# A change to a kernel

A Trainium2 kernel in raw Bass. Each change is traced through the code before it is run; then its result is given, and at the end why.

## The inputs

From the reference program:

~~~python
kernel_name = 'mk_seq_postln_d1_jaxref_r4_90f761'
_drawn_inputs = setup_inputs
def setup_inputs(seed: int=0):
    np.random.seed(seed)
    _w = jnp.asarray
    def _L0_attn_setup():
        import jax, jax.numpy as jnp
        import numpy as np
        NUM_HEADS = 16
        ATT_WINDOW = 128
        GLOBAL_SIZE = 64
        key = jax.random.key(seed)
        ks = jax.random.split(key, 10)
        B, S, HID = (1, 512, 256)
        w = lambda k: jax.random.normal(k, (HID, HID), jnp.float32) * 0.02
        b = lambda k: jax.random.normal(k, (HID,), jnp.float32) * 0.02
        return {'x': jax.random.normal(ks[0], (B, S, HID), jnp.float32), 'wq': w(ks[1]), 'bq': b(ks[2]), 'wk': w(ks[3]), 'bk': b(ks[4]), 'wv': w(ks[5]), 'bv': b(ks[6]), 'wo': w(ks[7]), 'bo': b(ks[8])}
    _L0_attn_in = _L0_attn_setup()
    def _L0_ffn_setup():
        import jax, jax.numpy as jnp
        import numpy as np
        B, T, D, E, H = (8, 512, 256, 8, 64)
        LN_EPS = 1e-05
        key = jax.random.key(seed)
        ks = jax.random.split(key, 4)
        return {'x': jax.random.normal(ks[0], (B, T, D), dtype=jnp.float32), 'Wg': jax.random.normal(ks[1], (E, D), dtype=jnp.float32) * 0.02, 'ln_scale': jnp.ones((E, D), dtype=jnp.float32), 'ln_bias': jnp.zeros((E, D), dtype=jnp.float32), 'W1': jax.random.normal(ks[2], (E, D, H), dtype=jnp.float32) * 0.02, 'b1': jnp.zeros((E, H), dtype=jnp.float32), 'W2': jax.random.normal(ks[3], (E, H, D), dtype=jnp.float32) * 0.02, 'b2': jnp.zeros((E, D), dtype=jnp.float32)}
    _L0_ffn_in = _L0_ffn_setup()
    _d = {'L0_attn_x': _L0_attn_in['x'], 'L0_attn_wq': _L0_attn_in['wq'], 'L0_attn_bq': _L0_attn_in['bq'], 'L0_attn_wk': _L0_attn_in['wk'], 'L0_attn_bk': _L0_attn_in['bk'], 'L0_attn_wv': _L0_attn_in['wv'], 'L0_attn_bv': _L0_attn_in['bv'], 'L0_attn_wo': _L0_attn_in['wo'], 'L0_attn_bo': _L0_attn_in['bo'], 'L0_ffn_Wg': _L0_ffn_in['Wg'], 'L0_ffn_ln_scale': _L0_ffn_in['ln_scale'], 'L0_ffn_ln_bias': _L0_ffn_in['ln_bias'], 'L0_ffn_W1': _L0_ffn_in['W1'], 'L0_ffn_b1': _L0_ffn_in['b1'], 'L0_ffn_W2': _L0_ffn_in['W2'], 'L0_ffn_b2': _L0_ffn_in['b2']}
    _x0 = _d['L0_attn_x']
    _d['L0_attn_x'] = jax.random.normal(jax.random.fold_in(jax.random.key(seed), 1), (2, 2048, 256), dtype=_x0.dtype)
    del _x0
    return _d
def setup_inputs(seed=0):
    import zlib
    import numpy as np
    out = dict(_drawn_inputs(seed))
    spreads = {'L0_ffn_ln_scale': (1.0, 0.6),
     'L0_ffn_ln_bias': (0.0, 2.0),
     'L0_ffn_b1': (0.0, 0.8),
     'L0_ffn_b2': (0.0, 0.1)}
    factors = {'L0_attn_wq': 8.0,
     'L0_attn_bq': 8.0,
     'L0_attn_wk': 8.0,
     'L0_attn_bk': 40.745,
     'L0_attn_wv': 8.0,
     'L0_attn_bv': 4.929,
     'L0_attn_wo': 5.678,
     'L0_attn_bo': 5.328}
    for name, (base, spread) in spreads.items():
        noise = np.random.default_rng([zlib.crc32(name.encode()), seed]).standard_normal(out[name].shape)
        drawn = base * np.exp(spread * noise) if base else spread * noise
        out[name] = jnp.asarray(drawn.astype(out[name].dtype))
    for name, factor in factors.items():
        out[name] = (out[name] * factor).astype(out[name].dtype)
    return out
~~~

## The kernel

This version passes the check below. Parts that the changes do not touch are left out, as marked.

~~~python
import concourse.bass as bass
from concourse import mybir
from contextlib import ExitStack
def windowed_attention_then_top1_experts(
    nc: bass.Bass,
    x_dram: bass.AP,
    wq_dram: bass.AP,
    bq_dram: bass.AP,
    wk_dram: bass.AP,
    bk_dram: bass.AP,
    wv_dram: bass.AP,
    bv_dram: bass.AP,
    wo_dram: bass.AP,
    bo_dram: bass.AP,
    wg_dram: bass.AP,
    ln_scale_dram: bass.AP,
    ln_bias_dram: bass.AP,
    w1_dram: bass.AP,
    b1_dram: bass.AP,
    w2_dram: bass.AP,
    b2_dram: bass.AP,
    out_dram: bass.AP,
):
    fp32 = mybir.dt.float32
    bf16 = mybir.dt.bfloat16
    i32 = mybir.dt.int32
    ALU = mybir.AluOpType
    ACT = mybir.ActivationFunctionType
    AX = mybir.AxisListType
    P = 128
    B, S, HID = x_dram.shape
    HEADS = 16
    DH = HID // HEADS
    WINDOW = 128
    GLOBALS = 64
    STRIDE = S // GLOBALS
    GPW = WINDOW // STRIDE
    NW = B * S // WINDOW
    WPB = S // WINDOW
    KC = HID // P
    UNITS = 4
    HPU = HEADS // UNITS
    VP = 32
    VA = DH + 1
    NV = HEADS * VA
    EXW = NV + HEADS
    SCALE = float(DH) ** -0.5
    CUT = -1.0e30
    EXPERTS, _, EH = w1_dram.shape
    FC = EXPERTS * EH // P
    EPC = P // EH
    EPS = 1e-5
    TG = 4
    NG = NW // TG
    NVEC = 3 * EXPERTS + 3
    GT = TG * P
    RSQRT_SEED = float(0x5F3759DF)
    NEWTON = 3
    NEWTON_STEPS = 2 + 4 * NEWTON
    ctx = ExitStack()
    with ctx:
        def sb(name, shape, dt=fp32):
            return ctx.enter_context(nc.sbuf_tensor(name, shape, dt))
        def sem(name):
            return ctx.enter_context(nc.semaphore(name))
        rows = sb("rows", [P, NW * HID])
# ... lines 67 to 73 left out
        ident_b = sb("ident_b", [P, P], bf16)
# ... lines 75 to 119 left out
        residual = sb("residual_t", [P, 2, HID])
        bn6 = sb("bn6", [P, TG, 6])
        mean_var = sb("mean_var", [P, 2, 2])
        stats = sb("stats_t", [P, NW * 2])
        rs1 = sb("rs1", [P, NW])
        var1 = sb("var1", [P, NW])
        rs2 = sb("rs2", [P, NW])
        nt = sb("newton_t", [P, NW])
        ny = sb("newton_y", [P, NW])
        nx = sb("newton_x", [P, NW])
# ... lines 130 to 134 left out
        w1s = sb("w1s", [P, KC, EXPERTS * EH])
# ... lines 136 to 144 left out
        rank = sb("rank", [P, EXPERTS])
        rank_i = sb("rank_i", [P, EXPERTS], i32)
        xh = pg[:, 0:2, :].rearrange("p u (t n) -> p (u t) n", t=TG // 2)
        xhT = xsum[:, 0, :].rearrange("p (b c n) -> p b c n", b=2, c=KC)
        zmax = sb("zmax", [P, 2, TG])
        hit = sb("hit", [P, TG, EXPERTS])
        onehot = sb("onehot", [P, TG, 3, EXPERTS], bf16)
        ohT = sb("ohT", [3 * EXPERTS, 2, GT], bf16)
        hT = xsum[:, 1, :].rearrange("p (f n) -> p f n", f=FC)
        hm = table[:, 0:4096].rearrange("p (b f n) -> p b f n", b=2, f=FC)
        ysum = table[:, 4096:6144].rearrange("p (b t n) -> p b t n", b=2, t=TG)
        ystat = sb("ystat", [P, 2, TG, 2])
        yrs = sb("yrs", [P, 3, TG])
        yout = table[:, 6144:8192].rearrange("p (b t n) -> p b t n", b=2, t=TG)
        scratch = nc.dram_tensor("global_sums", (P, EXW), fp32, kind="Internal").ap()
        ps = ctx.enter_context(nc.psum_tensor("ps", [P, 8, 512], fp32))
        ps_score = [ps[:, 0, :], ps[:, 1, :]]
        ps_dT = [ps[:, 2, :], ps[:, 3, :]]
# ... lines 163 to 166 left out
        def quad(u):
            return slice(32 * u, 32 * u + 32)
# ... lines 169 to 178 left out
        def row(ap, w, width):
            return ap[:, bass.ds(w * width, width)]
        def need(eng, s, count):
            if not isinstance(count, int) or count > 0:
                eng.wait_ge(s, count)
# ... lines 184 to 250 left out
        residual_ready = sem("residual_ready")
        bn_ready = sem("bn_ready")
        stats_ready = sem("stats_ready")
        moments_ready = sem("moments_ready")
        kept = [sem("kept0"), sem("kept1")]
        ln_step = sem("ln_step")
        xh_ready = sem("xh_ready")
        x1_ready = sem("x1_ready")
        xhT_in_psum = sem("xhT_in_psum")
        xhT_ready = sem("xhT_ready")
        z_in_psum = sem("z_in_psum")
        route_step = sem("route_step")
        onehot_ready = sem("onehot_ready")
        ohT_in_psum = sem("ohT_in_psum")
        ohT_ready = sem("ohT_ready")
        h_in_psum = sem("h_in_psum")
        mask_in_psum = sem("mask_in_psum")
        h_ready = sem("h_ready")
        hm_ready = sem("hm_ready")
        y_in_psum = sem("y_in_psum")
        ysum_ready = sem("ysum_ready")
        ybn_ready = sem("ybn_ready")
        ystat_ready = sem("ystat_ready")
        y_newton = sem("y_newton")
        yout_ready = sem("yout_ready")
        stored = [sem("stored0"), sem("stored1")]
        WQ, WK, WV, WO = range(4)
        x_w = x_dram.rearrange("b (w p) d -> p (b w) d", p=P)
        block = ctx.enter_context(nc.Block())
        LOOP_A = (3, NW - 1)
        def attention_steps(eng, step):
            for t in range(-1, LOOP_A[0]):
                step(t, t % 2)
            with eng.Fori(LOOP_A[0], LOOP_A[1] - 1, 2) as t:
                for k in range(2):
                    step(t + k, (LOOP_A[0] + k) % 2, steady=True)
            for t in range(LOOP_A[1], NW + 2):
                step(t, t % 2)
        def live(w, steady):
            return steady or 0 <= w < NW
        LOOP_B = (2, NG - 2)
        def expert_steps(eng, step):
            for n in range(-1, LOOP_B[0]):
                step(n, n % 2)
            with eng.Fori(LOOP_B[0], LOOP_B[1] - 1, 2) as n:
                for k in range(2):
                    step(n + k, (LOOP_B[0] + k) % 2, steady=True)
            for n in range(LOOP_B[1], NG + 1):
                step(n, n % 2)
        def live_group(n, steady):
            return steady or 0 <= n < NG
        @block.sync
        def _(sp):
            sp.dma_start(xg[:], x_dram.rearrange("b (g s) d -> (b g) s d", s=STRIDE)[:, 0, :]).then_inc(ld_xg, 16)
            for i, w in enumerate((wq_dram, wk_dram, wv_dram, wo_dram)):
                sp.dma_start(w_raw[:, i, :, :], w.rearrange("(c p) n -> p c n", p=P)).then_inc(ld_w, 16)
            x_t = x_w
            rows_v = rows[:].rearrange("p (w d) -> p w d", d=HID)
            for i in range(8):
                k = NW // 8
                sp.dma_start(rows_v[:, i * k:(i + 1) * k, :], x_t[:, i * k:(i + 1) * k, :]).then_inc(ld_x[i], 16)
            for c in range(KC):
                sp.dma_start(w1[:, c, :, :], w1_dram[:, c * P:(c + 1) * P, :].rearrange("e p h -> p e h")).then_inc(ld_w1, 16)
            sp.dma_start(w2[:], w2_dram.rearrange("(c e) h d -> (e h) c d", e=EPC)).then_inc(ld_w2, 16)
            sp.wait_ge(g_rows_ready, 2)
            sp.dma_start(scratch, g_row[:]).then_inc(g_stored, 16)
            sp.wait_ge(g_stored, 16)
            sp.wait_ge(table_zero, 1)
            sp.dma_start(table[0:P:STRIDE, :].rearrange("a (w c) -> a w c", c=EXW),
                         scratch.rearrange("(w a) c -> a w c", a=GPW)).then_inc(table_ready, 16)
            def step(t, p, steady=False):
                if live(t + 1, steady):
                    need(sp, xT_in_psum, t)
                    sp.dma_start(xs[:, 1 - p, :], x_w[:, bass.ds(t + 1, 1), :]).then_inc(xs_ready[1 - p], 16)
                if live(t - 3, steady):
                    sp.wait_ge(residual_ready, t - 2)
                    sp.dma_start(row(rows, t - 3, HID), residual[:, 1 - p, :]).then_inc(kept[1 - p], 16)
            attention_steps(sp, step)
            sp.wait_ge(residual_ready, NW)
            sp.dma_start(row(rows, NW - 1, HID), residual[:, (NW - 1) % 2, :]).then_inc(kept[(NW - 1) % 2], 16)
            def step(n, p, steady=False):
                if live_group(n - 1, steady):
                    sp.wait_ge(yout_ready, n)
                    out_t = out_dram.rearrange("b (w p) d -> p (b w) d", p=P)
                    sp.dma_start(out_t[:, bass.ds((n - 1) * TG, TG), :], yout[:, 1 - p, :, :]).then_inc(stored[1 - p], 16)
            expert_steps(sp, step)
            for p in range(2):
                sp.wait_ge(stored[p], 16 * (NG // 2))
        @block.gpsimd
        def _(pool):
            pool.memset(ident[:], 0.0).then_inc(pool_const, 1)
            pool.memset(ident_b[:], 0.0).then_inc(pool_const, 1)
            pool.memset(pick[:], 0.0).then_inc(pool_const, 1)
            pool.wait_ge(pool_const, 3)
# ... lines 345 to 374 left out
            def step(t, p, steady=False):
                nxt, cur, prev, pp = (live(t + k, steady) for k in (1, 0, -1, -2))
                def cut(u):
                    pool.wait_ge(shifted_ready, 4 * t + u + 1)
                    part = shifted[:, u, :].rearrange("p (h j) -> p h j", j=P)[:, :, 0:P:STRIDE]
                    pool.tensor_tensor(part, part, cut_cols[:], ALU.add).then_inc(cut_ready, 1)
                if cur:
                    cut(0)
                if prev:
                    pool.wait_ge(rest_ready, t)
                    pool.wait_ge(e_ready, t)
                    e = e_val[:, 1 - p, :]
                    r = wide(rest[:, 1 - p, :])
                    pool.tensor_tensor(r, r, e[:, 0:HEADS].unsqueeze(2).broadcast_to([P, HEADS, VA]),
                                       ALU.mult).then_inc(rest_step, 1)
                    pool.tensor_tensor(wide(gl[:]), wide(table[:, bass.ds((t - 1) * EXW, NV)]),
                                       e[:, HEADS:2 * HEADS].unsqueeze(2).broadcast_to([P, HEADS, VA]),
                                       ALU.mult).then_inc(rest_step, 1)
                    pool.wait_ge(rest_step, 3 * t - 1)
                    pool.tensor_tensor(rest[:, 1 - p, :], rest[:, 1 - p, :], gl[:], ALU.add).then_inc(rest_step, 1)
                if cur:
                    cut(1)
                if cur:
                    cut(2)
                if pp:
                    need(pool, residual_ready, t - 3)
                    pool.tensor_tensor(biased[:, p, :], row(rows, t - 2, HID), out_bias[:], ALU.add).then_inc(biased_ready, 1)
                if cur:
                    cut(3)
                    need(pool, e_ready, t - 1)
                    pool.wait_ge(guard_ready, 4 * t + 4)
                    pool.tensor_tensor(e_arg[:, p, 0:HEADS], zeros16[:], guard[:, p, :], ALU.subtract)
                    pool.tensor_tensor(e_arg[:, p, HEADS:2 * HEADS], table[:, bass.ds(t * EXW + NV, HEADS)],
                                       guard[:, p, :], ALU.subtract).then_inc(e_arg_ready, 1)
                if prev:
                    need(pool, aT_in_psum, t - 2)
                    pool.wait_ge(rden_ready, t)
                    pool.tensor_tensor(attn[:, 1 - p, :].rearrange("p (h e) -> p h e", e=DH),
                                       wide(num[:, 1 - p, :])[:, :, 0:DH],
                                       rden[:, 1 - p, :].unsqueeze(2).broadcast_to([P, HEADS, DH]),
                                       ALU.mult).then_inc(attn_ready, 1)
            attention_steps(pool, step)
        @block.scalar
        def _(act):
            act.dma_start(bo_wide[:], bo_dram.rearrange("(a n) -> a n", a=1).broadcast_to([P, HID])).then_inc(ld_bo, 16)
            for i, src in enumerate((wg_dram, ln_scale_dram, ln_bias_dram)):
                act.dma_start(vec_rows[EXPERTS * i:EXPERTS * (i + 1), :], src).then_inc(ld_gate, 16)
# ... lines 422 to 451 left out
            def step(t, p, steady=False):
                nxt, cur, prev, pp = (live(t + k, steady) for k in (1, 0, -1, -2))
                def exp(w, u):
                    g = 4 * w + u
                    need(act, pv_in_psum, g - 3)
                    act.wait_ge(dT_in_psum, g + 1)
                    act.activation(probs[:, u, :], ps_dT[u % 2], ACT.Exp).then_inc(probs_ready, 1)
                if prev:
                    exp(t - 1, 2)
                    need(act, rest_step, 3 * (t - 2))
                    act.wait_ge(e_arg_ready, t)
                    act.activation(e_val[:, 1 - p, :], e_arg[:, 1 - p, :], ACT.Exp).then_inc(e_ready, 1)
                if nxt:
                    need(act, kv_in_psum, t)
                    act.wait_ge(xT_in_psum, t + 2)
                    copy(xT[:, 1 - p, :, :].rearrange("p c n -> p (c n)"), ps_xq[:, 0:HID]).then_inc(xT_ready, 1)
                if prev:
                    exp(t - 1, 3)
                if pp:
                    need(act, o_in_psum, t - 3)
                    act.wait_ge(aT_in_psum, t - 1)
                    copy(aT[:, p, :, :].rearrange("p c n -> p (c n)"), ps_rao[:, 0:HID]).then_inc(aT_ready, 1)
                if nxt:
                    need(act, scores_in_psum, 4 * t)
                    act.wait_ge(kv_in_psum, t + 2)
                    for c in range(KC):
                        last = act.activation(kT[:, 1 - p, c, :], ps_kv[:, c * P:(c + 1) * P], ACT.Identity,
                                              bias=bk_col[:, c:c + 1])
                    last.then_inc(k_ready, 1)
                if cur:
                    exp(t, 0)
                if prev:
                    need(act, sums_in_psum, t - 1)
                    act.wait_ge(pv_in_psum, 4 * t)
                    copy(pvT[:], ps_pv).then_inc(pvT_ready, 1)
                if nxt:
                    need(act, pv_in_psum, 4 * t)
                    copy(padded(va[:, 1 - p, :])[:, :, 0:DH],
                         ps_kv[:, HID:2 * HID].rearrange("p (h e) -> p h e", e=DH)).then_inc(v_ready, 1)
                if cur:
                    exp(t, 1)
            attention_steps(act, step)
            def step(n, p, steady=False):
                nxt, cur, prev = (live_group(n + k, steady) for k in (1, 0, -1))
                def evacuate(pair):
                    act.wait_ge(xhT_in_psum, 2 * (n + 1) + pair + 1)
                    need(act, h_in_psum, 4 * n)
                    act.activation(xhT[:, 1 - p, :, pair * 2 * P:(pair + 1) * 2 * P].rearrange("p c (t n) -> p t c n", t=2),
                                   ps[:, 6, :].rearrange("p (t c n) -> p t c n", t=2, c=KC), ACT.Copy).then_inc(xhT_ready, 1)
                for c in range(FC):
                    if nxt and c >= 2:
                        evacuate(c - 2)
                    if cur:
                        need(act, hm_ready, 4 * n + c - 3)
                        act.wait_ge(h_in_psum, 4 * n + c + 1)
                        act.activation(hT[:, c, :], ps[:, c % 2, :], ACT.Gelu, bias=b1s[:, c:c + 1]).then_inc(h_ready, 1)
                if nxt:
                    act.wait_ge(ohT_in_psum, n + 2)
                    act.activation(ohT[:, 1 - p, :], ps[0:3 * EXPERTS, 7, 64:64 + GT // 2].bitcast(bf16), ACT.Copy).then_inc(ohT_ready, 1)
            act.wait_ge(ffn_w_ready, 1)
            expert_steps(act, step)
        @block.vector
        def _(dve):
            count = [0]
            def link(ins):
                count[0] += 1
                ins.then_inc(dve_const, 1)
                dve.wait_ge(dve_const, count[0])
            dve.wait_ge(pool_const, 13)
# ... lines 521 to 602 left out
            def step(t, p, steady=False):
# ... lines 604 to 614 left out
                def shift(u):
                    need(dve, dT_in_psum, 4 * t + u - 3)
                    dve.wait_ge(guard_ready, 4 * t + u + 1)
                    dve.tensor_tensor(keys(shifted[:, u, :]), keys(ps_score[u % 2]),
                                      by_head(guard[:, p, :])[:, u].unsqueeze(3).broadcast_to([P, KC, 2, P]),
                                      ALU.subtract).then_inc(shifted_ready, 1)
                def queries(c):
                    dve.wait_ge(q_in_psum, t + 2)
                    return dve.scalar_tensor_tensor(qm[:, 1 - p, c, :, :],
                                                    ps_xq[:, HID + c * P:HID + (c + 1) * P].unsqueeze(1).broadcast_to([P, 2, P]),
                                                    bq_col[:, c:c + 1], q_scale[:], ALU.add, ALU.mult)
                if cur:
                    reduce(0)
                    need(dve, num_ready, t - 1)
                    dve.wait_ge(r_in_psum, t + 1)
                    dve.tensor_tensor(rest[:, p, :], ps_rao[:, 0:NV], v_all[:, bass.ds(t // WPB * NV, NV)],
                                      ALU.add).then_inc(rest_ready, 1)
                    bound(0)
                if cur:
# ... lines 634 to 674 left out
                if pp:
                    dve.bn_aggr(mean_var[:, p, :], bn6[:, 0, :]).then_inc(stats_ready, 1)
                if prev:
                    if pp:
                        dve.wait_ge(stats_ready, t - 1)
                    dve.wait_ge(num_ready, t)
                    dve.reciprocal(rden[:, 1 - p, :], wide(num[:, 1 - p, :])[:, :, DH]).then_inc(rden_ready, 1)
                elif pp:
                    dve.wait_ge(stats_ready, t - 1)
                if pp:
                    dve.tensor_copy(row(stats, t - 2, 2), mean_var[:, p, :]).then_inc(moments_ready, 1)
            attention_steps(dve, step)
            def rsqrt(x, y, t, signal, start):
                k = [0]
                def link(ins):
                    k[0] += 1
                    ins.then_inc(signal, 1)
                    dve.wait_ge(signal, start + k[0])
                link(dve.tensor_scalar(t.bitcast(i32), x.bitcast(i32), 1, None, ALU.logical_shift_right))
                link(dve.tensor_scalar(y.bitcast(i32), t.bitcast(i32), -1.0, RSQRT_SEED, ALU.mult, ALU.add))
                for _ in range(NEWTON):
                    link(dve.tensor_tensor(t, y, y, ALU.mult))
                    link(dve.tensor_tensor(t, t, x, ALU.mult))
                    link(dve.tensor_scalar(t, t, -0.5, 1.5, ALU.mult, ALU.add))
                    link(dve.tensor_tensor(y, y, t, ALU.mult))
                return start + k[0]
            dve.wait_ge(moments_ready, NW)
            for k in kept:
                dve.wait_ge(k, 16 * (NW // 2))
            var = stats[:].rearrange("p (w s) -> p w s", s=2)[:, :, 1]
            done = [0]
            def ln_link(ins):
                done[0] += 1
                ins.then_inc(ln_step, 1)
                dve.wait_ge(ln_step, done[0])
            ln_link(dve.tensor_scalar(nx[:], var, EPS, None, ALU.add))
            done[0] = rsqrt(nx[:], rs1[:], nt[:], ln_step, done[0])
            ln_link(dve.tensor_tensor(var1[:], rs1[:], rs1[:], ALU.mult))
            ln_link(dve.tensor_tensor(var1[:], var1[:], var, ALU.mult))
            ln_link(dve.tensor_scalar(var1[:], var1[:], EPS, None, ALU.add))
            done[0] = rsqrt(var1[:], rs2[:], nt[:], ln_step, done[0])
            ln_link(dve.tensor_tensor(rs2[:], rs1[:], rs2[:], ALU.mult))
            def step(n, p, steady=False):
                nxt, cur, prev = (live_group(n + k, steady) for k in (1, 0, -1))
                def normalise(j):
                    w = TG * (n + 1) + j
                    need(dve, xhT_in_psum, 2 * (n + 1) - 2 + j // 2 + 1)
                    dve.tensor_scalar(xh[:, j, :], row(rows, w, HID), stats[:, bass.ds(2 * w, 1)], rs2[:, bass.ds(w, 1)],
                                      ALU.subtract, ALU.mult).then_inc(xh_ready, 1)
                    dve.tensor_scalar(row(rows, w, HID), row(rows, w, HID), stats[:, bass.ds(2 * w, 1)], rs1[:, bass.ds(w, 1)],
                                      ALU.subtract, ALU.mult).then_inc(x1_ready, 1)
                def finish(j):
                    w = TG * (n - 1) + j
                    dve.wait_ge(y_in_psum, w + 1)
                    dve.wait_ge(x1_ready, w + 1)
                    dve.tensor_tensor(ysum[:, 1 - p, j, :], ps[:, 4 + j % 2, 0:HID], row(rows, w, HID), ALU.add).then_inc(ysum_ready, 1)
                    dve.wait_ge(ysum_ready, w + 1)
                    dve.bn_stats(bn6[:, j, :], ysum[:, 1 - p, j, :]).then_inc(ybn_ready, 1)
                for c in range(FC):
                    if nxt and c < 2:
                        normalise(2 * c)
                        normalise(2 * c + 1)
                    if cur:
                        dve.wait_ge(h_ready, 4 * n + c + 1)
                        dve.wait_ge(mask_in_psum, 4 * n + c + 1)
                        need(dve, y_in_psum, 4 * (n - 1))
                        dve.tensor_tensor(hm[:, p, c, :], ps[:, 2 + c % 2, :], hT[:, c, :], ALU.mult).then_inc(hm_ready, 1)
                    if nxt and c == FC - 1:
                        z = ps[:, 7, 0:TG * EXPERTS].rearrange("p (t e) -> p t e", e=EXPERTS)
                        r = 4 * (n + 1)
                        dve.wait_ge(z_in_psum, n + 2)
                        dve.tensor_reduce(zmax[:, 0, :], z, op=ALU.max, axis=AX.X).then_inc(route_step, 1)
                        dve.wait_ge(route_step, r + 1)
                        dve.tensor_tensor(hit[:], z, zmax[:, 0, :].unsqueeze(2).broadcast_to([P, TG, EXPERTS]), ALU.is_equal).then_inc(route_step, 1)
                        dve.wait_ge(route_step, r + 2)
                        dve.tensor_tensor(hit[:], hit[:], rank[:].unsqueeze(1).broadcast_to([P, TG, EXPERTS]), ALU.mult).then_inc(route_step, 1)
                        dve.wait_ge(route_step, r + 3)
                        dve.tensor_reduce(zmax[:, 1, :], hit[:], op=ALU.max, axis=AX.X).then_inc(route_step, 1)
                        dve.wait_ge(route_step, r + 4)
                        dve.tensor_tensor(onehot[:], hit[:].unsqueeze(2).broadcast_to([P, TG, 3, EXPERTS]),
                                          zmax[:, 1, :].unsqueeze(2).unsqueeze(2).broadcast_to([P, TG, 3, EXPERTS]),
                                          ALU.is_equal).then_inc(onehot_ready, 1)
                    if prev:
                        finish(c)
                if prev:
                    dve.wait_ge(ybn_ready, 4 * n)
                    dve.memset(yrs[:, 0, :], EPS)
                    for j in range(TG):
                        last = dve.bn_aggr(ystat[:, 1 - p, j, :], bn6[:, j, :])
                    last.then_inc(ystat_ready, 1)
                    k = (n - 1) * (NEWTON_STEPS + 1)
                    dve.wait_ge(ystat_ready, n)
                    dve.tensor_tensor(yrs[:, 0, :], ystat[:, 1 - p, :, 1], yrs[:, 0, :], ALU.add).then_inc(y_newton, 1)
                    dve.wait_ge(y_newton, k + 1)
                    rsqrt(yrs[:, 0, :], yrs[:, 1, :], yrs[:, 2, :], y_newton, k + 1)
                    need(dve, stored[1 - p], 16 * ((n - 1) // 2))
                    for j in range(TG):
                        last = dve.tensor_scalar(yout[:, 1 - p, j, :], ysum[:, 1 - p, j, :], ystat[:, 1 - p, j, 0:1],
                                                 yrs[:, 1, j:j + 1], ALU.subtract, ALU.mult)
                    last.then_inc(yout_ready, 1)
            expert_steps(dve, step)
        @block.tensor
        def _(pe):
            mm = nc.tensor.matmul
            def product(out, lhsT, rhs):
                for c in range(KC):
                    last = mm(out, lhsT(c), rhs(c), start=(c == 0), stop=(c == KC - 1))
                return last
# ... lines 783 to 928 left out
            pe.wait_ge(ffn_w_ready, 1)
            pe.wait_ge(residual_ready, NW)
            pe.wait_ge(ld_w2, 16)
            def step(n, p, steady=False):
                nxt, cur, prev = (live_group(n + k, steady) for k in (1, 0, -1))
                for c in range(FC):
                    if cur:
                        if c == 0:
                            pe.wait_ge(xhT_ready, 2 * n + 2)
                            pe.wait_ge(ohT_ready, n + 1)
                        need(pe, hm_ready, 4 * n + c - 1)
                        mm(ps[:, 2 + c % 2, :], pick[:, c, :], ohT[:, p, :], start=True, stop=True).then_inc(mask_in_psum, 1)
                        need(pe, h_ready, 4 * n + c - 1)
                        product(ps[:, c % 2, :], lambda k: w1s[:, k, c * P:(c + 1) * P], lambda k: xhT[:, p, k, :]).then_inc(h_in_psum, 1)
                    if nxt and c < 2:
                        g = 2 * (n + 1) + c
                        need(pe, xhT_ready, g)
                        pe.wait_ge(xh_ready, 2 * g + 2)
                        for j in range(2):
                            for k in range(KC):
                                last = nc.tensor.transpose(ps[:, 6, (j * KC + k) * P:(j * KC + k + 1) * P],
                                                           xh[:, 2 * c + j, k * P:(k + 1) * P], ident[:])
                        last.then_inc(xhT_in_psum, 1)
                    if nxt and c == 2:
                        pe.wait_ge(xhT_ready, 2 * n + 4)
                        need(pe, ohT_ready, n + 1)
                        for j in range(TG):
                            last = product(ps[:, 7, j * EXPERTS:(j + 1) * EXPERTS],
                                           lambda k: xhT[:, 1 - p, k, j * P:(j + 1) * P], lambda k: vecT[:, k, 0:EXPERTS])
                        last.then_inc(z_in_psum, 1)
                    if prev:
                        w = TG * (n - 1) + c
# ... lines 961 to 964 left out
                        for f in range(FC):
                            mm(y, hm[:, 1 - p, f, c * P:(c + 1) * P], w2[:, f, :], start=(f == 0), stop=False)
                        mm(y, ohT[:, 1 - p, c * P:(c + 1) * P], b2_stack[:], start=False, stop=True).then_inc(y_in_psum, 1)
                if nxt:
                    pe.wait_ge(onehot_ready, n + 2)
                    for j in range(TG):
                        last = nc.tensor.transpose(ps[0:3 * EXPERTS, 7, 64 + j * P // 2:64 + (j + 1) * P // 2].bitcast(bf16),
                                                   onehot[:, j, :, :].rearrange("p r e -> p (r e)"), ident_b[:])
                    last.then_inc(ohT_in_psum, 1)
            expert_steps(pe, step)
_INS = ['L0_attn_x', 'L0_attn_wq', 'L0_attn_bq', 'L0_attn_wk', 'L0_attn_bk', 'L0_attn_wv', 'L0_attn_bv',
        'L0_attn_wo', 'L0_attn_bo', 'L0_ffn_Wg', 'L0_ffn_ln_scale', 'L0_ffn_ln_bias', 'L0_ffn_W1', 'L0_ffn_b1',
        'L0_ffn_W2', 'L0_ffn_b2']
_OUTS = [((2, 2048, 256), 'float32')]
def kernel(**inputs):
# ... lines 980 to 985 left out
    for name in _INS:
        a = _np.ascontiguousarray(inputs[name])
        arrays[f"in_{name}_dram"] = a
        args.append(nc.dram_tensor(f"in_{name}_dram", a.shape, _mybir.dt.from_np(a.dtype), kind="ExternalInput").ap())
    for i, (shape, dtype) in enumerate(_OUTS):
        dt = _mybir.dt.from_np(_np.dtype(dtype))
        args.append(nc.dram_tensor(f"out_{i}_dram", shape, dt, kind="ExternalOutput").ap())
# ... lines 993 to 997 left out
~~~

## The check

Each version is built for the chip and then run in the instruction-level simulator with its race detector on. The run must end, and the outputs must be finite and agree with the reference within bounds. A version can fail by a data race, a semaphore race, a deadlock, NaN or inf, wrong values, a read of memory that it has not written, or a refusal by the build. The simulator fills memory that was never written with NaN and refuses most reads of bytes that still belong to an earlier tile.

## Change 1, to the kernel above

~~~diff
--- before.py
+++ after.py
@@ -154,8 +154,10 @@
         hm = table[:, 0:4096].rearrange("p (b f n) -> p b f n", b=2, f=FC)
         ysum = table[:, 4096:6144].rearrange("p (b t n) -> p b t n", b=2, t=TG)
         ystat = sb("ystat", [P, 2, TG, 2])
-        yrs = sb("yrs", [P, 3, TG])
+        yrs = sb("yrs", [P, 2, TG])
         yout = table[:, 6144:8192].rearrange("p (b t n) -> p b t n", b=2, t=TG)
+        yvar = sb("yvar", [P, TG])
+        ytmp = sb("ytmp", [P, TG])
         scratch = nc.dram_tensor("global_sums", (P, EXW), fp32, kind="Internal").ap()
         ps = ctx.enter_context(nc.psum_tensor("ps", [P, 8, 512], fp32))
         ps_score = [ps[:, 0, :], ps[:, 1, :]]
@@ -252,10 +254,11 @@
         bn_ready = sem("bn_ready")
         stats_ready = sem("stats_ready")
         moments_ready = sem("moments_ready")
+        centred = sem("centred")
         kept = [sem("kept0"), sem("kept1")]
         ln_step = sem("ln_step")
+        ln_ready = sem("ln_ready")
         xh_ready = sem("xh_ready")
-        x1_ready = sem("x1_ready")
         xhT_in_psum = sem("xhT_in_psum")
         xhT_ready = sem("xhT_ready")
         z_in_psum = sem("z_in_psum")
@@ -272,12 +275,15 @@
         ybn_ready = sem("ybn_ready")
         ystat_ready = sem("ystat_ready")
         y_newton = sem("y_newton")
+        yrs_ready = sem("yrs_ready")
+        y_centred = sem("y_centred")
         yout_ready = sem("yout_ready")
         stored = [sem("stored0"), sem("stored1")]
         WQ, WK, WV, WO = range(4)
         x_w = x_dram.rearrange("b (w p) d -> p (b w) d", p=P)
         block = ctx.enter_context(nc.Block())
         LOOP_A = (3, NW - 1)
+        EARLY = NW - TG
         def attention_steps(eng, step):
             for t in range(-1, LOOP_A[0]):
                 step(t, t % 2)
@@ -295,7 +301,7 @@
             with eng.Fori(LOOP_B[0], LOOP_B[1] - 1, 2) as n:
                 for k in range(2):
                     step(n + k, (LOOP_B[0] + k) % 2, steady=True)
-            for n in range(LOOP_B[1], NG + 1):
+            for n in range(LOOP_B[1], NG + 2):
                 step(n, n % 2)
         def live_group(n, steady):
             return steady or 0 <= n < NG
@@ -323,16 +329,16 @@
                     need(sp, xT_in_psum, t)
                     sp.dma_start(xs[:, 1 - p, :], x_w[:, bass.ds(t + 1, 1), :]).then_inc(xs_ready[1 - p], 16)
                 if live(t - 3, steady):
-                    sp.wait_ge(residual_ready, t - 2)
+                    sp.wait_ge(centred, t - 2)
                     sp.dma_start(row(rows, t - 3, HID), residual[:, 1 - p, :]).then_inc(kept[1 - p], 16)
             attention_steps(sp, step)
-            sp.wait_ge(residual_ready, NW)
+            sp.wait_ge(centred, NW)
             sp.dma_start(row(rows, NW - 1, HID), residual[:, (NW - 1) % 2, :]).then_inc(kept[(NW - 1) % 2], 16)
             def step(n, p, steady=False):
-                if live_group(n - 1, steady):
-                    sp.wait_ge(yout_ready, n)
+                if live_group(n - 2, steady):
+                    sp.wait_ge(yout_ready, n - 1)
                     out_t = out_dram.rearrange("b (w p) d -> p (b w) d", p=P)
-                    sp.dma_start(out_t[:, bass.ds((n - 1) * TG, TG), :], yout[:, 1 - p, :, :]).then_inc(stored[1 - p], 16)
+                    sp.dma_start(out_t[:, bass.ds((n - 2) * TG, TG), :], yout[:, p, :, :]).then_inc(stored[p], 16)
             expert_steps(sp, step)
             for p in range(2):
                 sp.wait_ge(stored[p], 16 * (NG // 2))
@@ -399,6 +405,10 @@
                 if pp:
                     need(pool, residual_ready, t - 3)
                     pool.tensor_tensor(biased[:, p, :], row(rows, t - 2, HID), out_bias[:], ALU.add).then_inc(biased_ready, 1)
+                if live(t - 3, steady):
+                    pool.wait_ge(stats_ready, t - 2)
+                    pool.tensor_tensor(residual[:, 1 - p, :], residual[:, 1 - p, :],
+                                       mean_var[:, 1 - p, 0:1].broadcast_to([P, HID]), ALU.subtract).then_inc(centred, 1)
                 if cur:
                     cut(3)
                     need(pool, e_ready, t - 1)
@@ -414,6 +424,24 @@
                                        rden[:, 1 - p, :].unsqueeze(2).broadcast_to([P, HEADS, DH]),
                                        ALU.mult).then_inc(attn_ready, 1)
             attention_steps(pool, step)
+            pool.wait_ge(stats_ready, NW)
+            last = (NW - 1) % 2
+            pool.tensor_tensor(residual[:, last, :], residual[:, last, :],
+                               mean_var[:, last, 0:1].broadcast_to([P, HID]), ALU.subtract).then_inc(centred, 1)
+            def normalise(m, p):
+                part = ysum[:, p, :, :]
+                need(pool, stored[p], 16 * (m // 2))
+                pool.wait_ge(ystat_ready, m + 1)
+                pool.tensor_tensor(yout[:, p, :, :], part, ystat[:, p, :, 0:1].broadcast_to([P, TG, HID]),
+                                   ALU.subtract).then_inc(y_centred, 1)
+                pool.wait_ge(y_centred, m + 1)
+                pool.wait_ge(yrs_ready, m + 1)
+                pool.tensor_tensor(yout[:, p, :, :], yout[:, p, :, :],
+                                   yrs[:, p, :].unsqueeze(2).broadcast_to([P, TG, HID]), ALU.mult).then_inc(yout_ready, 1)
+            def step(n, p, steady=False):
+                if live_group(n - 2, steady):
+                    normalise(n - 2, p)
+            expert_steps(pool, step)
         @block.scalar
         def _(act):
             act.dma_start(bo_wide[:], bo_dram.rearrange("(a n) -> a n", a=1).broadcast_to([P, HID])).then_inc(ld_bo, 16)
@@ -491,24 +519,40 @@
                 if cur:
                     exp(t, 1)
             attention_steps(act, step)
+            def scale_rows(n, pair):
+                for j in (2 * pair, 2 * pair + 1):
+                    w = TG * n + j
+                    act.activation(xh[:, j, :], row(rows, w, HID), ACT.Copy, scale=rs2[:, bass.ds(w, 1)]).then_inc(xh_ready, 1)
             def step(n, p, steady=False):
                 nxt, cur, prev = (live_group(n + k, steady) for k in (1, 0, -1))
                 def evacuate(pair):
+                    need(act, h_in_psum, 4 * n)
                     act.wait_ge(xhT_in_psum, 2 * (n + 1) + pair + 1)
-                    need(act, h_in_psum, 4 * n)
                     act.activation(xhT[:, 1 - p, :, pair * 2 * P:(pair + 1) * 2 * P].rearrange("p c (t n) -> p t c n", t=2),
                                    ps[:, 6, :].rearrange("p (t c n) -> p t c n", t=2, c=KC), ACT.Copy).then_inc(xhT_ready, 1)
+                    if live_group(n + 2, steady):
+                        scale_rows(n + 2, pair)
                 for c in range(FC):
-                    if nxt and c >= 2:
-                        evacuate(c - 2)
                     if cur:
                         need(act, hm_ready, 4 * n + c - 3)
                         act.wait_ge(h_in_psum, 4 * n + c + 1)
                         act.activation(hT[:, c, :], ps[:, c % 2, :], ACT.Gelu, bias=b1s[:, c:c + 1]).then_inc(h_ready, 1)
+                    if nxt and c < 2:
+                        evacuate(c)
                 if nxt:
+                    need(act, mask_in_psum, 4 * n)
                     act.wait_ge(ohT_in_psum, n + 2)
                     act.activation(ohT[:, 1 - p, :], ps[0:3 * EXPERTS, 7, 64:64 + GT // 2].bitcast(bf16), ACT.Copy).then_inc(ohT_ready, 1)
+                if not steady and n == 0:
+                    for k in kept:
+                        act.wait_ge(k, 16 * (NW // 2))
+                    act.wait_ge(ln_ready, 2)
             act.wait_ge(ffn_w_ready, 1)
+            for k in kept:
+                act.wait_ge(k, 16 * (EARLY // 2))
+            act.wait_ge(ln_ready, 1)
+            for pair in range(2):
+                scale_rows(0, pair)
             expert_steps(act, step)
         @block.vector
         def _(dve):
@@ -623,6 +667,8 @@
                     return dve.scalar_tensor_tensor(qm[:, 1 - p, c, :, :],
                                                     ps_xq[:, HID + c * P:HID + (c + 1) * P].unsqueeze(1).broadcast_to([P, 2, P]),
                                                     bq_col[:, c:c + 1], q_scale[:], ALU.add, ALU.mult)
+                if not steady and t == NW:
+                    factors(0, EARLY)
                 if cur:
                     reduce(0)
                     need(dve, num_ready, t - 1)
@@ -683,7 +729,6 @@
                     dve.wait_ge(stats_ready, t - 1)
                 if pp:
                     dve.tensor_copy(row(stats, t - 2, 2), mean_var[:, p, :]).then_inc(moments_ready, 1)
-            attention_steps(dve, step)
             def rsqrt(x, y, t, signal, start):
                 k = [0]
                 def link(ins):
@@ -698,80 +743,104 @@
                     link(dve.tensor_scalar(t, t, -0.5, 1.5, ALU.mult, ALU.add))
                     link(dve.tensor_tensor(y, y, t, ALU.mult))
                 return start + k[0]
-            dve.wait_ge(moments_ready, NW)
+            ln_done = [0]
+            def factors(first, end):
+                part = slice(first, end)
+                var = stats[:].rearrange("p (w s) -> p w s", s=2)[:, part, 1]
+                def ln_link(ins):
+                    ln_done[0] += 1
+                    ins.then_inc(ln_step, 1)
+                    dve.wait_ge(ln_step, ln_done[0])
+                dve.wait_ge(moments_ready, end)
+                ln_link(dve.tensor_scalar(nx[:, part], var, EPS, None, ALU.add))
+                ln_done[0] = rsqrt(nx[:, part], rs1[:, part], nt[:, part], ln_step, ln_done[0])
+                ln_link(dve.tensor_tensor(var1[:, part], rs1[:, part], rs1[:, part], ALU.mult))
+                ln_link(dve.tensor_tensor(var1[:, part], var1[:, part], var, ALU.mult))
+                ln_link(dve.tensor_scalar(var1[:, part], var1[:, part], EPS, None, ALU.add))
+                ln_done[0] = rsqrt(var1[:, part], rs2[:, part], nt[:, part], ln_step, ln_done[0])
+                dve.tensor_tensor(rs2[:, part], rs1[:, part], rs2[:, part], ALU.mult).then_inc(ln_ready, 1)
+            attention_steps(dve, step)
+            factors(EARLY, NW)
             for k in kept:
                 dve.wait_ge(k, 16 * (NW // 2))
-            var = stats[:].rearrange("p (w s) -> p w s", s=2)[:, :, 1]
-            done = [0]
-            def ln_link(ins):
-                done[0] += 1
-                ins.then_inc(ln_step, 1)
-                dve.wait_ge(ln_step, done[0])
-            ln_link(dve.tensor_scalar(nx[:], var, EPS, None, ALU.add))
-            done[0] = rsqrt(nx[:], rs1[:], nt[:], ln_step, done[0])
-            ln_link(dve.tensor_tensor(var1[:], rs1[:], rs1[:], ALU.mult))
-            ln_link(dve.tensor_tensor(var1[:], var1[:], var, ALU.mult))
-            ln_link(dve.tensor_scalar(var1[:], var1[:], EPS, None, ALU.add))
-            done[0] = rsqrt(var1[:], rs2[:], nt[:], ln_step, done[0])
-            ln_link(dve.tensor_tensor(rs2[:], rs1[:], rs2[:], ALU.mult))
             def step(n, p, steady=False):
-                nxt, cur, prev = (live_group(n + k, steady) for k in (1, 0, -1))
-                def normalise(j):
-                    w = TG * (n + 1) + j
-                    need(dve, xhT_in_psum, 2 * (n + 1) - 2 + j // 2 + 1)
-                    dve.tensor_scalar(xh[:, j, :], row(rows, w, HID), stats[:, bass.ds(2 * w, 1)], rs2[:, bass.ds(w, 1)],
-                                      ALU.subtract, ALU.mult).then_inc(xh_ready, 1)
-                    dve.tensor_scalar(row(rows, w, HID), row(rows, w, HID), stats[:, bass.ds(2 * w, 1)], rs1[:, bass.ds(w, 1)],
-                                      ALU.subtract, ALU.mult).then_inc(x1_ready, 1)
+                nxt, cur, prev, pp = (live_group(n + k, steady) for k in (1, 0, -1, -2))
+                y = yrs[:, p, :]
+                def newton(k):
+                    at = NEWTON_STEPS * (n - 2)
+                    if k == 0:
+                        dve.wait_ge(ystat_ready, n - 1)
+                        last = dve.tensor_scalar(yvar[:], ystat[:, p, :, 1], EPS, None, ALU.add)
+                    else:
+                        dve.wait_ge(y_newton, at + k)
+                    if k == 1:
+                        last = dve.tensor_scalar(ytmp[:].bitcast(i32), yvar[:].bitcast(i32), 1, None, ALU.logical_shift_right)
+                    if k == 2:
+                        if not steady:
+                            need(dve, yout_ready, n - 3)
+                        last = dve.tensor_scalar(y.bitcast(i32), ytmp[:].bitcast(i32), -1.0, RSQRT_SEED, ALU.mult, ALU.add)
+                    if k >= 3:
+                        i = (k - 3) % 4
+                        if i == 0:
+                            last = dve.tensor_tensor(ytmp[:], y, y, ALU.mult)
+                        if i == 1:
+                            last = dve.tensor_tensor(ytmp[:], ytmp[:], yvar[:], ALU.mult)
+                        if i == 2:
+                            last = dve.tensor_scalar(ytmp[:], ytmp[:], -0.5, 1.5, ALU.mult, ALU.add)
+                        if i == 3:
+                            last = dve.tensor_tensor(y, y, ytmp[:], ALU.mult)
+                    last.then_inc(yrs_ready if k == NEWTON_STEPS else y_newton, 1)
+                def newtons(first, end):
+                    if pp:
+                        for k in range(first, end):
+                            newton(k)
                 def finish(j):
                     w = TG * (n - 1) + j
+                    if j == 0:
+                        need(dve, y_centred, n - 2)
                     dve.wait_ge(y_in_psum, w + 1)
-                    dve.wait_ge(x1_ready, w + 1)
-                    dve.tensor_tensor(ysum[:, 1 - p, j, :], ps[:, 4 + j % 2, 0:HID], row(rows, w, HID), ALU.add).then_inc(ysum_ready, 1)
+                    dve.scalar_tensor_tensor(ysum[:, 1 - p, j, :], row(rows, w, HID), rs1[:, bass.ds(w, 1)],
+                                             ps[:, 4 + j % 2, 0:HID], ALU.mult, ALU.add).then_inc(ysum_ready, 1)
+                    newtons(4 * j, min(4 * j + 2, NEWTON_STEPS + 1))
                     dve.wait_ge(ysum_ready, w + 1)
                     dve.bn_stats(bn6[:, j, :], ysum[:, 1 - p, j, :]).then_inc(ybn_ready, 1)
+                z = ps[:, 7, 0:TG * EXPERTS].rearrange("p (t e) -> p t e", e=EXPERTS)
+                def route(k):
+                    dve.wait_ge(z_in_psum, n + 2) if k == 0 else dve.wait_ge(route_step, 4 * (n + 1) + k)
+                    if k == 0:
+                        dve.tensor_reduce(zmax[:, 0, :], z, op=ALU.max, axis=AX.X).then_inc(route_step, 1)
+                    if k == 1:
+                        dve.tensor_tensor(hit[:], z, zmax[:, 0, :].unsqueeze(2).broadcast_to([P, TG, EXPERTS]),
+                                          ALU.is_equal).then_inc(route_step, 1)
+                    if k == 2:
+                        dve.tensor_tensor(hit[:], hit[:], rank[:].unsqueeze(1).broadcast_to([P, TG, EXPERTS]),
+                                          ALU.mult).then_inc(route_step, 1)
+                    if k == 3:
+                        dve.tensor_reduce(zmax[:, 1, :], hit[:], op=ALU.max, axis=AX.X).then_inc(route_step, 1)
+                    if k == 4:
+                        dve.tensor_tensor(onehot[:], hit[:].unsqueeze(2).broadcast_to([P, TG, 3, EXPERTS]),
+                                          zmax[:, 1, :].unsqueeze(2).unsqueeze(2).broadcast_to([P, TG, 3, EXPERTS]),
+                                          ALU.is_equal).then_inc(onehot_ready, 1)
                 for c in range(FC):
-                    if nxt and c < 2:
-                        normalise(2 * c)
-                        normalise(2 * c + 1)
                     if cur:
                         dve.wait_ge(h_ready, 4 * n + c + 1)
                         dve.wait_ge(mask_in_psum, 4 * n + c + 1)
                         need(dve, y_in_psum, 4 * (n - 1))
                         dve.tensor_tensor(hm[:, p, c, :], ps[:, 2 + c % 2, :], hT[:, c, :], ALU.mult).then_inc(hm_ready, 1)
-                    if nxt and c == FC - 1:
-                        z = ps[:, 7, 0:TG * EXPERTS].rearrange("p (t e) -> p t e", e=EXPERTS)
-                        r = 4 * (n + 1)
-                        dve.wait_ge(z_in_psum, n + 2)
-                        dve.tensor_reduce(zmax[:, 0, :], z, op=ALU.max, axis=AX.X).then_inc(route_step, 1)
-                        dve.wait_ge(route_step, r + 1)
-                        dve.tensor_tensor(hit[:], z, zmax[:, 0, :].unsqueeze(2).broadcast_to([P, TG, EXPERTS]), ALU.is_equal).then_inc(route_step, 1)
-                        dve.wait_ge(route_step, r + 2)
-                        dve.tensor_tensor(hit[:], hit[:], rank[:].unsqueeze(1).broadcast_to([P, TG, EXPERTS]), ALU.mult).then_inc(route_step, 1)
-                        dve.wait_ge(route_step, r + 3)
-                        dve.tensor_reduce(zmax[:, 1, :], hit[:], op=ALU.max, axis=AX.X).then_inc(route_step, 1)
-                        dve.wait_ge(route_step, r + 4)
-                        dve.tensor_tensor(onehot[:], hit[:].unsqueeze(2).broadcast_to([P, TG, 3, EXPERTS]),
-                                          zmax[:, 1, :].unsqueeze(2).unsqueeze(2).broadcast_to([P, TG, 3, EXPERTS]),
-                                          ALU.is_equal).then_inc(onehot_ready, 1)
+                    if nxt and c == 2:
+                        for k in range(5):
+                            route(k)
                     if prev:
                         finish(c)
-                if prev:
-                    dve.wait_ge(ybn_ready, 4 * n)
-                    dve.memset(yrs[:, 0, :], EPS)
+                    elif pp:
+                        newtons(4 * c, min(4 * c + 2, NEWTON_STEPS + 1))
+                    if prev and c == FC - 1:
+                        dve.wait_ge(ybn_ready, 4 * n)
+                    newtons(4 * c + 2, min(4 * c + 4, NEWTON_STEPS + 1))
+                if prev:
                     for j in range(TG):
                         last = dve.bn_aggr(ystat[:, 1 - p, j, :], bn6[:, j, :])
                     last.then_inc(ystat_ready, 1)
-                    k = (n - 1) * (NEWTON_STEPS + 1)
-                    dve.wait_ge(ystat_ready, n)
-                    dve.tensor_tensor(yrs[:, 0, :], ystat[:, 1 - p, :, 1], yrs[:, 0, :], ALU.add).then_inc(y_newton, 1)
-                    dve.wait_ge(y_newton, k + 1)
-                    rsqrt(yrs[:, 0, :], yrs[:, 1, :], yrs[:, 2, :], y_newton, k + 1)
-                    need(dve, stored[1 - p], 16 * ((n - 1) // 2))
-                    for j in range(TG):
-                        last = dve.tensor_scalar(yout[:, 1 - p, j, :], ysum[:, 1 - p, j, :], ystat[:, 1 - p, j, 0:1],
-                                                 yrs[:, 1, j:j + 1], ALU.subtract, ALU.mult)
-                    last.then_inc(yout_ready, 1)
             expert_steps(dve, step)
         @block.tensor
         def _(pe):
@@ -949,6 +1018,12 @@
                                 last = nc.tensor.transpose(ps[:, 6, (j * KC + k) * P:(j * KC + k + 1) * P],
                                                            xh[:, 2 * c + j, k * P:(k + 1) * P], ident[:])
                         last.then_inc(xhT_in_psum, 1)
+                    if nxt and c == 3:
+                        pe.wait_ge(onehot_ready, n + 2)
+                        for j in range(TG):
+                            last = nc.tensor.transpose(ps[0:3 * EXPERTS, 7, 64 + j * P // 2:64 + (j + 1) * P // 2].bitcast(bf16),
+                                                       onehot[:, j, :, :].rearrange("p r e -> p (r e)"), ident_b[:])
+                        last.then_inc(ohT_in_psum, 1)
                     if nxt and c == 2:
                         pe.wait_ge(xhT_ready, 2 * n + 4)
                         need(pe, ohT_ready, n + 1)
@@ -965,12 +1040,6 @@
                         for f in range(FC):
                             mm(y, hm[:, 1 - p, f, c * P:(c + 1) * P], w2[:, f, :], start=(f == 0), stop=False)
                         mm(y, ohT[:, 1 - p, c * P:(c + 1) * P], b2_stack[:], start=False, stop=True).then_inc(y_in_psum, 1)
-                if nxt:
-                    pe.wait_ge(onehot_ready, n + 2)
-                    for j in range(TG):
-                        last = nc.tensor.transpose(ps[0:3 * EXPERTS, 7, 64 + j * P // 2:64 + (j + 1) * P // 2].bitcast(bf16),
-                                                   onehot[:, j, :, :].rearrange("p r e -> p (r e)"), ident_b[:])
-                    last.then_inc(ohT_in_psum, 1)
             expert_steps(pe, step)
 _INS = ['L0_attn_x', 'L0_attn_wq', 'L0_attn_bq', 'L0_attn_wk', 'L0_attn_bk', 'L0_attn_wv', 'L0_attn_bv',
         'L0_attn_wo', 'L0_attn_bo', 'L0_ffn_Wg', 'L0_ffn_ln_scale', 'L0_ffn_ln_bias', 'L0_ffn_W1', 'L0_ffn_b1',
~~~

### Trace

1. The diff, in order.
- Buffers: `yrs` becomes [P, 2, TG]; new `yvar`, `ytmp`.
- Semaphores: new `centred`, `ln_ready`, `yrs_ready`, `y_centred`; `x1_ready` goes. `EARLY = NW - TG`; the expert tail runs to NG + 1.
- SP: `kept` DMAs wait on `centred`; output stores move one step later, group n-2, buffer `p`.
- Pool: subtracts the mean in `residual`; new output `normalise`.
- ACT: `scale_rows` writes `xh`; `evacuate` moves to c < 2; the `ohT` copy gains a `mask_in_psum` wait; new `kept` and `ln_ready` waits.
- DVE: `factors` is split in two; Newton steps are spread over group n-2; `finish` uses `scalar_tensor_tensor`; `route` moves to c == 2.
- PE: the onehot transposes move from the end of the step into c == 3, ahead of the `prev` block.

2. Sizes and trips. B*S = 4096, so NW = 32, NG = 8, EARLY = 28. Loop A covers -1..2, then 3..30, then 31..33. Loop B covers -1..1, then 2..5, then 6..9. The added SBUF is two [P, 4] fp32 tiles less one row of `yrs`, which is negligible.

3. Does the Pool centring race with the mean or the DMA? At t = 10, Pool waits `stats_ready` >= 8, so window 7 is aggregated, then updates `residual[:, 1]` and increments `centred` to 8. SP waits `centred` >= 8 before its DMA. Window 9 reuses the same slots; the wait before its residual write is in the left-out part of `step`, so it is not judged. The last window, 31, is centred after the loop with `stats_ready` >= 32, and SP waits `centred` >= 32. At t = 10 the needed statistics come from DVE step 9, before the `rden` that Pool step 9 already consumed, so no cycle appears in the printed lines.

4. Are the early factors sound? `factors(0, EARLY)` runs at t = 32 and waits `moments_ready` >= 28; windows through 29 are already copied by step 31. Every link inside waits `ln_step`, and the last multiply raises `ln_ready`. ACT waits each `kept` >= 16*14, windows 0..27, and `ln_ready` >= 1. Rows 28..31 are group 7, scaled at n = 5; the n == 0 waits on `kept` >= 256 and `ln_ready` >= 2 come earlier. That holds.

5. Is `xh` overwritten while PE reads it? At n = 2, pair 0, `scale_rows(4, 0)` follows `xhT_in_psum` >= 7, which is group 3 pair 0 transposed. PE then asks `xh_ready` >= 2*8+2 = 18 for group 4 pair 0, and the count after groups 0..3 is 16. The counts agree. `xh` aliases `pg`, whose attention use is left out, so the earlier first write is not judged.

6. Does `evacuate` at c < 2 deadlock? At n = 2, ACT does gelu 0, evacuate 0, gelu 1, evacuate 1. PE does h0, transposes 0, h1, then transposes 1, which need `xhT_ready` >= 7 from evacuate 0. PE c = 2 waits `xhT_ready` >= 8, then z. DVE at c = 2 waits `z_in_psum` >= 4, then `route` raises `onehot_ready` to 4, which PE awaits at c = 3. Each producer is ahead of its consumer. `xhT[:, 1 - p]` is protected by `h_in_psum` >= 8.

7. Newton chain. NEWTON_STEPS = 14, so k = 0..14. The pieces are 0-1, 2-3, 4-5, up to 12-13 and 14, all once. Each k waits `y_newton` at 14*(n-2)+k, and the last raises `yrs_ready`. In steady trips the `yrs[:, p]` rewrite has no `yout_ready` wait. `finish(0)` has waited `y_centred` >= n-2, whose subtract follows group n-4's multiply on Pool. Per-core order on Pool covers that reuse: each Q7 core finishes its share of the multiply before it starts the subtract, and the subtract's increment needs all eight cores.

8. Output path. Pool waits `stored[p]` >= 16*(m // 2) before overwriting `yout`; SP stores group n-2 after `yout_ready` >= n-1. `ysum[:, 1 - p]` reuse waits `y_centred` >= n-2, which is group n-3. `ystat[:, 1 - p]` is rewritten later in that step, so it is covered too. `scalar_tensor_tensor` has one PSUM tensor and one SBUF tensor, within the Trainium skill's PSUM rule for VectorE.

9. Bank 7. PE rewrites z after `ohT_ready` >= n+1, and DVE has finished with z before `onehot_ready` >= n+2. ACT reads the transposes before the next z. No overlap in the bank.

10. What orders the `ohT` overwrite? At step n, ACT writes `ohT[:, 1 - p, :]` for group n+1. That slot held group n-1, whose readers are its masks at step n-1 and `mm(y, ohT[:, 1 - p, c * P:(c + 1) * P], b2_stack[:], ...)` at step n, c = 0..3, in the `prev` block.
- Before the change, `ohT_in_psum` was raised after the whole c loop, hence after all four y products.
- Now the transposes at c == 3 stand above the `prev` block. At n = 1 PE issues mask 3, h 3, transposes (`ohT_in_psum` = 3), then y for c = 3, which reads `ohT[:, 0, 384:512]`.
- ACT at n = 1 waits `mask_in_psum` >= 4 and `ohT_in_psum` >= 3, then writes all of `ohT[:, 0, :]`.

11. Could another ACT wait imply the fourth y product? Its waits in the step are `hm_ready` up to 4n, `h_in_psum` up to 4n+4, `xhT_in_psum`, `mask_in_psum` and `ohT_in_psum`. All are met by work ahead of y(3). The `hm_ready` waits reach DVE, whose `y_in_psum` wait is 4(n-1) = 0 at n = 1, and whose `finish(3)` comes after its last `hm`. None gives `y_in_psum` >= 4. At c = 3 the left-out lines 961 to 964, inside the y block, run after the transposes and cannot hold ACT's copy back. The Trainium skill's in-order matmul completion makes `ohT_in_psum` cover earlier products only, not the later one. The write and the read are unordered, at n = 1 and every later step with both `nxt` and `prev`.

12. Weighing. No cycle and no illegal operand turned up in the printed lines. The fault is ACT's copy into `ohT[:, 1 - p, :]` against PE's c = 3 bias product of group n-1, unordered from step n = 1. Wrong bias values could follow, but a race detector should meet the missing order first. The forecast is a data race.

Verdict before the run: it fails with a data race (chance of passing: 4 in 100).

### Result

The version failed with a data race.

~~~text
RaceCondition: Single-core race (core 0)
WRITE(ohT) without proper synchronization with prior op READ(ohT) which is PE instruction #2409, but this WRITE is only synchronized with PE instructions through #2404.
Prior Instruction I-3328 :  PE Matmult out=[dt.float32@ps_set+2560:[[4096, 128], [1, 256]]] in=[dt.bfloat16@b2_stack_set:[[256, 24], [1, 256]], dt.bfloat16@ohT_set+384:[[1024, 24], [1, 128]]] start_tensor_calc=False stop_tensor_calc=True tile_size=(32, 128) tile_position=(0, 0)  update:S[y_in_psum]++1
Current Instruction I-824 : ACT Activation wait:S[ohT_in_psum]>=3 out=[dt.bfloat16@ohT_set:[[1024, 24], [1, 512]]] in=[dt.bfloat16@ps_set+7296:[[8192, 24], [1, 512]], 0, 1, 0] func=ActivationFunctionType.Copy  update:S[ohT_ready]++1
~~~

## Trying a fix

Step 10 found this: PE #2409 is the c = 3 bias product at n = 1, `ohT_set+384`; I-824 is ACT's copy after `ohT_in_psum` >= 3, covering PE only through #2404. ACT needs `y_in_psum` >= 4n; waiting there keeps the earlier transposes.

~~~diff
--- before.py
+++ after.py
@@ -541,5 +541,5 @@
                         evacuate(c)
                 if nxt:
-                    need(act, mask_in_psum, 4 * n)
+                    need(act, y_in_psum, 4 * n)
                     act.wait_ge(ohT_in_psum, n + 2)
                     act.activation(ohT[:, 1 - p, :], ps[0:3 * EXPERTS, 7, 64:64 + GT // 2].bitcast(bf16), ACT.Copy).then_inc(ohT_ready, 1)
~~~

At step n, `y_in_psum` >= 4n covers all four bias products of group n-1, and in PE order also the masks that the replaced wait covered. PE's y(3) uses `hm` and `ohT` of group n-1 and, likely, a bank freed by `finish(1)`; none needs this copy, so no cycle is expected. PE wants `ohT_ready` only a step later. The remaining risk is a later fault, such as the output tail, that the early stop hid. Chance of passing: 87 in 100.

The patched version passed the check.

The run confirms that `y_in_psum` >= 4n closes the reported pair and that no other fault stops the check; the patched version was not run on a chip. That `finish(1)` frees the bank of y(3) rests on the left-out lines 961 to 964; the pass shows that they make no cycle with the new wait and that the race detector reports nothing on that bank. The patch cures the fault. The earlier transposes stay, but ACT's copy gives up its overlap with the group's fourth y product. Moving the transposes back below the `prev` block would also mend it, at the price of that part of the change.

## Why change 1 failed

An increment says nothing of later instructions on its queue. That rule comes from the code and the message; the Trainium skill's PSUM page adds that matmuls complete in program order. Before the change, `ohT_in_psum` rose after the whole c loop, so the wait for it covered all four y products. The skill makes engines independent unless a semaphore orders them, so a chip could read group 2's onehot in place of group 0's.

The trace in hindsight. The forecast before the first run was right, by the right cause. Steps 10 and 11 decided it: the count 3, the slot 0, the read of `ohT[:, 0, 384:512]` and the missing `y_in_psum` >= 4.

Step 7 is false in "Each k waits `y_newton` at 14*(n-2)+k": k = 0 waits `ystat_ready` >= n-1, and k = 1..14 wait `y_newton`. Its conclusion stands.

Steps 3 and 5 left the residual and `pg` guards to unprinted lines. Step 4 took `kept` >= 224 as windows 0..27 landed, which also rests on the unprinted wait before `residual` is reused. The patched version's pass settles these for the checker only.

To carry over. When a signalling instruction is moved earlier on its queue, list the reads and writes that it used to follow and now precedes. Where the waiting engine overwrites what one of them reads or writes, or reads what one of them writes, check that some other wait, direct or through another engine, still covers that access.
